# A change to a kernel

A Trainium2 kernel in raw Bass. Each change is traced through the code before it is run; then its result is given, and at the end why.

## The inputs

From the reference program:

~~~python
kernel_name = 'mk_xattn_ffn_d4_seqx_r8_81a8c9'
~~~

The reference program's inputs, by name, type and shape:

~~~text
x: float32 [8, 128, 512]
ctx_4096: float32 [8, 128, 512]
itok_BxS2_0_2047: int32 [8, 128]
mask_1x1xSxS2_ff0: float32 [1, 1, 128, 128]
L0_xattn_Wq: float32 [512, 512]
L0_xattn_Wk: float32 [512, 128]
L0_xattn_Wv: float32 [512, 128]
L0_xattn_Wo: float32 [512, 512]
L0_ffn_gate_t: int32 [1792, 512]
L0_ffn_up_t: int32 [1792, 512]
L0_ffn_down_t: int32 [512, 1792]
L0_ffn_gate_s: float32 [1792]
L0_ffn_up_s: float32 [1792]
L0_ffn_down_s: float32 [512]
L1_xattn_Wq: float32 [512, 4096]
L1_xattn_Wk: float32 [512, 1024]
L1_xattn_Wv: float32 [512, 1024]
L1_xattn_Wo: float32 [4096, 512]
L1_xattn_q_norm_w: float32 [128]
L1_xattn_k_norm_w: float32 [128]
L1_ffn_router_w: float32 [8, 512]
L1_ffn_router_b: float32 [8]
L1_ffn_A: float32 [8, 16, 512]
L1_ffn_Bm: float32 [8, 512, 16]
L2_xattn_Wq: float32 [512, 512]
L2_xattn_Wk: float32 [512, 128]
L2_xattn_Wv: float32 [512, 128]
L2_xattn_Wo: float32 [512, 512]
L2_ffn_W_gate: float32 [512, 8]
L2_ffn_b_gate: float32 [8]
L2_ffn_W_e: float32 [8, 512, 512]
L2_ffn_b_e: float32 [8, 512]
L3_xattn_q_proj_w: float32 [4096, 512]
L3_xattn_k_proj_w: float32 [1024, 512]
L3_xattn_v_proj_w: float32 [1024, 512]
L3_xattn_o_proj_w: float32 [512, 4096]
L3_xattn_q_norm_w: float32 [128]
L3_xattn_k_norm_w: float32 [128]
L3_ffn_base_w: float32 [512, 512]
L3_ffn_base_b: float32 [512]
L3_ffn_A: float32 [64, 512]
L3_ffn_B: float32 [16, 512, 64]
L3_ffn_router_w: float32 [16, 512]
~~~

## The kernel

This version passes the check below. Parts that the changes do not touch are left out, as marked.

~~~python
from contextlib import ExitStack
import numpy as np
import concourse.bass as bass
from concourse import mybir
F32 = mybir.dt.float32
F16 = mybir.dt.float16
BF16 = mybir.dt.bfloat16
I32 = mybir.dt.int32
U32 = mybir.dt.uint32
ALU = mybir.AluOpType
ACT = mybir.ActivationFunctionType
AXX = mybir.AxisListType.X
P = 128
B = 8
S = 128
# ... lines 16 to 19 left out
HPG = 4
ND = 16
# ... lines 22 to 29 left out
UNSCALE = 1.0 / WSCALE
QKV = DC * (HPG * P) + DC * 2 * P
WOUT = HPG * D
MAX_SCALE = 64.0
# ... lines 34 to 42 left out
for _name, _n in (("ident", P), ("max_head", HPG), ("iota", 16), ("gate_s", FC), ("up_s", FC),
# ... lines 44 to 48 left out
def weight_items():
    items, qkv, out = [], 0, 0
    def a(name, i, n, scaled=True):
        nonlocal qkv
        items.append((name, i, n, "qkv", qkv, scaled))
        qkv += 1
    def o(name, i, n, scaled=True):
        nonlocal out
        items.append((name, i, n, "out", out, scaled))
# ... lines 58 to 79 left out
        a("w_ffn2", e, 2048)
    a("w_qkv3", 0, QKV)
    for g in range(1, G):
        a("w_qkv3", g, QKV)
        o("w_out3", g, WOUT)
    a("w_ffn3a", 0, 2048 + 320)
    o("w_ffn3b", 0, 2048)
    a("w_ffn3b", 1, 2048)
    return items
ITEMS = weight_items()
NUMBER = {(name, i): k for k, (name, i, *_rest) in enumerate(ITEMS)}
PIECES = 4
# ... lines 92 to 98 stand in the diff
def piece_of(k, p):
    w = ITEMS[k][2] // PIECES
    return slice(p * w, (p + 1) * w)
CTX_AT = {0: (1,), 3: (2,), 4: (3,), 6: (4, 5), 7: (6, 7)}
# ... lines 103 to 109 stand in the diff
def ffn0_pieces(v):
    j, q = divmod(v, 4)
    if j + 1 < FP:
        k = NUMBER["w_ffn0", j + 1]
        if q < 2:
            return [(k, 2 * q), (k, 2 * q + 1)]
        return [(NUMBER["w_ffn0d", j], p) for p in range(PIECES)] if q == 2 else []
    if q == 0:
        return [(NUMBER["w_ffn0d", j], p) for p in range(PIECES)]
    return [(NUMBER["w_qkv1", 0], 2 * q - 2), (NUMBER["w_qkv1", 0], 2 * q - 1)] if q < 3 else []
def ffn2_tile(r):
    return (r // B, r % B) if r < 6 * B else (6 + r % 2, (r - 6 * B) // 2)
# ... lines 122 to 147 left out
TILES, LATE = (2, 1), (0, 1)
# ... lines 149 to 157 left out
NARROW_LOADS = [{b: NUMBER[item] + 2 for item, b in t.items()} for t in (
# ... lines 159 to 173 left out
def build(nc, ins, out):
    ctx = ExitStack()
    with ctx:
        def sb(name, shape, dt):
            return ctx.enter_context(nc.sbuf_tensor(name, [P] + shape, dt))
# ... lines 179 to 217 left out
        w_comb = sb("w_comb", [2], F32)
        masked = sb("masked", [HPG * S], F32)
        bd_hi, bd_lo = sb("bd_hi", [2, 4 * HPG * S], F16), sb("bd_lo", [2, 4 * HPG * S], F16)
        qh_hi, qh_lo = bd_hi, bd_lo
        ctx_raw = [expert_b[:, 2 * h:2 * h + 2, :] for h in range(4)]
        rope_ab = sb("rope_ab", [2, D], F32)
        rope_flat = rope_ab[:, :, :].rearrange("p a b -> p (a b)")
        rope_a, rope_b = rope_ab[:, 0, :], rope_ab[:, 1, :]
        ropek_a, ropek_b = sb("ropek_a", [P], F32), sb("ropek_b", [P], F32)
        posf = sb("posf", [B], F32)
        angle, turns, red = (sb(n, [B, 2, 8], F32) for n in ("angle", "turns", "red"))
# ... lines 229 to 235 stand in the diff
        max_parts = sb("max_parts", [4 * P], F16)
        max_slots = max_parts[:, :].rearrange("p (c s m j h t) -> p s j t m c h", s=4, m=2, j=2, h=HPG, t=2)[:, 3, 0]
        bd_flat = bd_lo[:, :, :].rearrange("p a b -> p (a b)")
        q_home = [bd_hi[:, 0, :], bd_hi[:, 1, :], bd_flat[:, 2048:4096]]
        k_home = [bd_flat[:, 0:1024], bd_flat[:, 1024:2048], kT[:, :, :].rearrange("p a b -> p (a b)")]
        def qst(b):
            return q_home[b % 3]
        def kst(b):
            return k_home[b % 3].rearrange("p (c m t) -> p c m t", c=4, m=2)
        def max_rows(b):
            return q_home[b % 3][96:128, :].rearrange("p (c h t) -> p h c t", c=4, h=HPG)
        q_parts = hid_flat[:, :].bitcast(F16)
        p16 = hid_flat[:, :].bitcast(F16)
        def p_part(part, h, tiles):
            at = part * tiles * HPG * S
            return p16[:, at:at + tiles * HPG * S].rearrange("p (j h t) -> p j h t", j=tiles, h=HPG)[:, :, h, :]
        def p_turned_slot(s, tiles):
            return 0 if tiles == 2 else s % 2 * 2 * HPG * S
        def p_turned_part(s, part, j, tiles):
            at = p_turned_slot(s, tiles) + (part * tiles + j) * HPG * S
            return pT_flat[:, at:at + HPG * S]
# ... lines 257 to 288 left out
        def q_bank(p):
            return bank[S0 if p in (1, 3) else Q]
# ... lines 291 to 298 left out
        bank = [ctx.enter_context(nc.psum_tensor(f"bank{i}", [P, 512], F32)) for i in range(8)]
        Q, KV, S0, S1, PT0, PT1, O, Y = range(8)
        def ln_bank(n, b):
            return bank[(O, Y, S1)[b % 3] if n == 0 else (Q, KV, S0)[b % 3] if n in (1, 5) and b < 6 else 4 + b % 4]
        def ln_slot(n, b):
            return (xn_slot if n in (1, 3, 4, 5, 7) or n == 0 and b < 2 else flow_slot)[b % 4]
        def gate_unit(v):
            j, ch, hf = v // 4, v // 2 % 2, v % 2
            return (j, hf, ch) if j in (0, FP - 1) else (j, ch, hf)
        def down_bank(r):
            return bank[DOWN_BANK[DOWN_LATE.index(r)] if r in DOWN_LATE else 4 + r % 4]
        def s_bank(b, g):
            return bank[(S0, KV, PT0, PT1)[g % 4] if b == 0 else (S0, KV if g < 4 else Q)[g % 2]]
        def o_bank(t):
            return bank[(S1, O, Y)[t % 3]]
        def halves16(q):
            return bank[q][:, :].bitcast(F16)
        def c(name):
            a, b = COLS[name]
            return const[:, a:b]
        ident = c("ident")
        def landed(k, p):
            src = raw[:, k % 2, 0:ITEMS[k][2]]
            if not ITEMS[k][5] and ITEMS[k][0] != "w_ffn0d":
                src = src.bitcast(I32)
            return src[:, piece_of(k, p)], WSCALE if ITEMS[k][5] else 1.0
# ... lines 325 to 350 left out
        (nb_projq, nb_proj, nb_maxT, nb_oT, nb_out) = (
            sem("nb_" + n) for n in ("projq", "proj", "maxT", "oT", "outp"))
# ... lines 353 to 356 left out
        (nb_vlo, nb_rope_q, nb_rope_k, nb_qlo, nb_klo, nb_max_hi, nb_max_lo, nb_max_rows, nb_inv, nb_on, nb_olo,
         nb_y, ng_max) = (
            sem(n) for n in ("nb_vlo", "nb_rope_q", "nb_rope_k", "nb_qlo", "nb_klo", "nb_max_hi", "nb_max_lo",
                             "nb_max_rows", "nb_inv", "nb_on", "nb_olo", "nb_y", "ng_max"))
        nb_max_rows_act, k_zero = sem("nb_max_rows_act"), sem("k_zero")
# ... lines 362 to 374 left out
        def _(sp):
# ... lines 376 to 400 left out
            def turn_probs(n, s):
# ... lines 402 to 405 left out
                at = p_turned_slot(s, TILES[n])
                sp.wait_ge(w_phi, U + 1)
                sp.dma_start_transpose(pT_flat[:, at:at + runs * S].rearrange("p (r t) -> p r t", r=runs),
                                       p16[:, 0:runs * S]).then_inc(w_turned_hi, 16)
                at += runs * S
                sp.wait_ge(w_plo, U + 1)
                sp.dma_start_transpose(pT_flat[:, at:at + runs * S].rearrange("p (r t) -> p r t", r=runs),
                                       p16[:, runs * S:2 * runs * S]).then_inc(w_turned, 16)
            def turn_narrow(n, b):
# ... lines 415 to 419 left out
                sp.wait_ge(nb_qparts if n == 0 else nb_qlo, b + 1)
# ... lines 421 to 468 left out
        def _(pool):
            def ones(n):
# ... lines 471 to 474 left out
                for m in range(2):
                    op = pool.memset(k_part_slots[:, 3, m], MAX_SCALE)
# ... lines 477 to 483 left out
            def ctx_low(b):
                pool.wait_ge(ctx_hi_split, b + 1)
                pool.tensor_tensor(ctxT_lo[:, :, b * S:(b + 1) * S], expert_b[:, b, :].rearrange("p (c t) -> p c t", c=DC),
                                   ctxT_hi[:, :, b * S:(b + 1) * S], ALU.subtract).then_inc(ctx_split, 1)
            def roped_q(b):
                pool.wait_ge(nb_rope_q, b + 1)
                if b:
                    pool.wait_ge(nb_qparts, b)
                pool.tensor_tensor(qn[:, :], rope_a, rope_b, ALU.add).then_inc(nb_qn, 1)
            def roped_k(b):
                pool.wait_ge(nb_rope_k, b + 1)
                if b:
                    pool.wait_ge(nb_kparts, b)
                pool.tensor_tensor(kn[:, 0:P], ropek_a[:, :], ropek_b[:, :], ALU.add).then_inc(nb_kn, 1)
            def q_lo(b):
                pool.wait_ge(nb_qhi, b + 1)
                pool.tensor_tensor(q_part_slots[:, 1], qn[:, :].rearrange("p (m c d) -> p m c d", m=2, d=ND),
                                   q_part_slots[:, 0], ALU.subtract).then_inc(nb_qparts, 1)
            def k_lo(b):
# ... lines 503 to 508 stand in the diff
                if j >= 4:
                    pool.wait_ge(ng_attn, J - 3)
                p32, hi, lo = p_ring(j)
                pool.tensor_tensor(lo, p32, hi, ALU.subtract).then_inc(ng_plo, 1)
            def narrow(n, rope):
                if rope:
                    roped_q(0)
                    roped_k(0)
                    q_lo(0)
                    k_lo(0)
                for j in range(-G, UNITS):
                    b, g = divmod(j, G)
                    f, p = b + 1, b + 2
                    if rope and b == -1 and g in CTX_AT:
                        for t in CTX_AT[g]:
                            ctx_low(t)
                    if j >= 0:
                        probs_lo(n, j)
                    if rope and g == 2 and p < B:
# ... lines 528 to 533 stand in the diff
                        k_lo(p)
            ones(0)
            zeros(0)
            pool.memset(max_parts[:, :], 0.0)
            pool.wait_ge(raw_loaded[0], 16)
            src, scale = landed(0, 1)
            hi, lo = split_to(0, 1)
            scaled = rope_flat[:, 0:QKV // PIECES]
            pool.tensor_scalar(scaled, src, scale, 1.0, ALU.mult, ALU.mult).then_inc(first_scaled, 1)
            pool.wait_ge(first_scaled, 1)
            pool.wait_ge(hi_split, 2)
            pool.tensor_tensor(lo, scaled, hi, ALU.subtract).then_inc(first_low, 1)
            ctx_low(0)
            pool.wait_ge(const_loaded, 16)
            pool.tensor_copy(ident_16[:, :], ident)
# ... lines 549 to 553 left out
            pool.tensor_tensor(wgate2_lo[:, :], wgate2[:, :], wgate2_hi[:, :], ALU.subtract).then_inc(wgate2_split, 1)
# ... lines 555 to 562 left out
        def _(pe):
# ... lines 564 to 601 left out
            def narrow(n, name, filler):
# ... lines 603 to 607 left out
                def proj_q(b, chunks):
                    if chunks[0] == 0:
                        pe.wait_ge(ln_lo, 2 * n * 2 * B + b + 1)
                        if b:
                            pe.wait_ge(nb_rope_q if n == 0 else nb_qlo, b)
                        if b >= 3:
                            pe.wait_ge(ng_max, (n * B + b - 1) * G)
                    mm = passes(bank[Q][:, :], [(xnT_hi[:, k, tok(b)], xnT_lo[:, k, tok(b)], wqh[:, k, :], wql[:, k, :])
# ... lines 616 to 618 left out
                def proj_kv(b, chunks=(0, 1, 2, 3)):
                    if n == 0 and chunks[0] == 0:
                        pe.wait_ge(ctx_split, b + 1)
                    if b and chunks[0] == 0:
                        pe.wait_ge(ng_max, (n * B + b - 1) * G + (6 if b == 1 else 4))
                        pe.wait_ge(nb_vlo, n * B + b)
                        if n == 1:
                            pe.wait_ge(nb_klo, b)
                    mm = passes(bank[KV][:, 0:256], [(ctxT_hi[:, k, tok(b)], ctxT_lo[:, k, tok(b)], wkh[:, k, :],
                                                      wkl[:, k, :]) for k in chunks], start=chunks[0] == 0,
                                stop=chunks[-1] == 3)
                    if chunks[-1] == 3:
                        mm.then_inc(nb_proj, 1)
                    if b == B - 1 and chunks[-1] == 3:
                        pe.wait_ge(nb_proj, (n + 1) * B)
                        pe.sem_inc(qkv_used, 1)
                def scores(b, e):
                    BB = n * B + b
                    J = BB * G + e
                    if e == 0:
# ... lines 639 to 641 left out
                        if b:
                            pe.wait_ge(nb_max_rows, BB)
                            pe.wait_ge(nb_max_rows_act, BB)
                    if n == 1 and b == 0 and e == 2:
                        pe.wait_ge(ln_lo, 4 * n * B + 6)
                    if b == 0 and e >= 4:
                        pe.wait_ge(ng_max, J - 3)
                    elif b:
                        pe.wait_ge(ng_max, J - 1)
                    if 1 <= b < B - 1 and e == 5:
                        pe.wait_ge(nb_rope_q if n == 0 else nb_qlo, b + 2)
                    ch, two = divmod(e, 2)
                    for i in range(2):
                        at = (ch * HPG + 2 * two + i) * P
                        mm = pe.matmul(s_bank(b, e)[:, i * 256:(i + 1) * 256], qst(b)[:, at:at + P],
                                       kst(b)[:, ch].rearrange("p m t -> p (m t)"), start=True, stop=True)
                    mm.then_inc(ng_scores, 1)
                def turn_max(b):
                    pe.wait_ge(nb_max_lo, n * B + b + 1)
                    if b == 0:
                        pe.wait_ge(nb_rope_q if n == 0 else nb_qlo, 2)
                    for to in (S0, Q):
                        for ch in range(4):
                            mm = pe.transpose(halves16(to)[:, ch * P:(ch + 1) * P], max_parts[:, ch * P:(ch + 1) * P],
                                              ident_16[:, :])
                    mm.then_inc(nb_maxT, 1)
                def turned_scores(j):
                    b, g = divmod(j, G)
                    if g == 0:
                        pe.wait_ge(nb_max_rows, n * B + b + 1)
                        pe.wait_ge(nb_max_rows_act, n * B + b + 1)
                    if j >= 2:
                        pe.wait_ge(ng_exp, n * UNITS + j - 1)
                    m, ch = divmod(g, 4)
                    pe.matmul(bank[PT0 + j % 2][:, :], kst(b)[:, ch, m, :], qst(b)[:, ch * 512:(ch + 1) * 512],
                              start=True, stop=True).then_inc(ng_turned, 1)
                def attend(j):
                    b, g = divmod(j, G)
                    BB = n * B + b
                    pe.wait_ge(ng_plo, n * UNITS + j + 1)
# ... lines 682 to 692 left out
                    for h in range(HPG):
                        at = (g % 4 * HPG + h) * (ND + 1)
                        mm = passes(o_bank(2 * b + g // 4)[:, at:at + ND + 1],
# ... lines 696 to 717 left out
                def early(b):
# ... lines 719 to 722 left out
                    if b == 5 and n == 1:
                        proj_kv(0)
                if n == 0:
# ... lines 726 to 730 left out
                    proj_kv(0)
                else:
                    normed(4, early)
                for j in range(-G, UNITS + 4):
# ... lines 735 to 739 left out
                        for e in scores_at(f, g)[:1]:
                            scores(f, e)
                    if 2 <= j <= UNITS + 1:
                        attend(j - 2)
                    if g in PROJ_Q_AT and p < B:
                        proj_q(p, PROJ_Q_AT[g])
                    if n == 0 and b == -1 and g in (1, 3, 4):
                        for t in {1: (2, 3), 3: (4, 5), 4: (6, 7)}[g]:
                            turn_tile(0, t)
                    if f < B:
                        for e in scores_at(f, g)[1:]:
# ... lines 751 to 758 stand in the diff
                        out_proj(b - 1, OUT_PROJ_AT[g])
                    if b == B - 1 and g >= 3:
                        turn_tile(4 * n + 1, g - 3)
                    if b == B and g < 3:
                        filler(g)
                    if g == 3 and b == B:
                        out_proj(b - 1, (0, 1, 2, 3))
            def gate_up(v, parts=(0, 1)):
                j, ch, hf = gate_unit(v)
                slot = ITEMS[NUMBER["w_ffn0", j]][4] % 2
                if v % 4 == 0 and parts[0] == 0:
# ... lines 770 to 772 left out
                for part in parts:
                    a = part * 1024 + ch * 512
# ... lines 775 to 789 left out
            def ffn0():
                def down_proj(j, b):
# ... lines 792 to 805 left out
                    mm = passes(down_bank(r)[:, :],
                                [(hid_hi[:, j % 2, ch, tok(b)], hid_lo[:, j % 2, ch, tok(b)],
                                  wo_hi[:, slot, ch * 512:(ch + 1) * 512],
                                  wo_lo[:, slot, ch * 512:(ch + 1) * 512]) for ch in range(2)])
# ... lines 810 to 847 left out
            def wide(n, ln, name, tiles):
                par_a, par_o = ITEMS[NUMBER["w_qkv" + name, 0]][4] % 2, ITEMS[NUMBER["w_out" + name, 0]][4] % 2
                width = tiles * S
                def scores(U, s):
# ... lines 852 to 855 left out
                    for h in range(HPG):
                        bk, at = divmod(h * width, 512)
                        q = slice(h * 512 + b * S, h * 512 + (b + 1) * S)
                        mm = passes(bank[S0 + bk][:, at:at + width],
# ... lines 860 to 1001 left out
            def turn_mixed(n, b, chunks):
# ... lines 1003 to 1005 left out
                for k in range(chunks):
                    at = bank[b % 2 if n == 0 else k // 4]
                    mm = pe.transpose(at[:, k % 4 * P:(k % 4 + 1) * P], mixed[:, b % 2, k * P:(k + 1) * P], ident)
# ... lines 1009 to 1136 left out
        def _(act):
            def high(k, p):
# ... lines 1139 to 1146 left out
                src, scale = landed(k, p)
                act.activation(split_to(k, p)[0], src, ACT.Copy, scale=scale).then_inc(hi_split, 1)
            def inverse_roots(n, g):
# ... lines 1150 to 1153 left out
                act.activation(ln_r0[:, lo:hi], ln_log[:, lo:hi], ACT.Exp, scale=-0.5).then_inc(ln_act, 1)
            def tile_high(n, b):
                act.wait_ge(ln_T, n * B + b + 1)
                act.activation(xnT_hi[:, :, b * S:(b + 1) * S],
                               ln_bank(n, b)[:, :].rearrange("p (c t) -> p c t", c=DC), ACT.Copy).then_inc(ln_hi, 1)
            def flow_norm(n, g):
                lo, hi = LN_GROUPS[n][g]
                act.wait_ge(ln_shift, flow_link(n, g) + 1)
                for b in range(lo, hi):
                    if b >= 4:
                        act.wait_ge(ln_T, n * B + b - 3)
                    act.activation(flow_slot[b % 4], x[:, b, :], ACT.Identity, bias=ln_b[:, b:b + 1],
                                   scale=ln_r[:, b:b + 1]).then_inc(ln_norm, 1)
# ... lines 1167 to 1172 left out
            def ctx_high(b):
                act.wait_ge(ctx_loaded[b // 2], 16)
                act.activation(ctxT_hi[:, :, b * S:(b + 1) * S], expert_b[:, b, :].rearrange("p (c t) -> p c t", c=DC),
                               ACT.Copy).then_inc(ctx_hi_split, 1)
            def narrow(n, rope):
                def q_part(b):
# ... lines 1179 to 1181 left out
                    if rope:
                        act.wait_ge(nb_qn, b + 1)
                        src, scale = qn[:, :], 1.0
                    else:
                        act.wait_ge(nb_projq, BB + 1)
                        src, scale = bank[Q][:, :], 0.25 * UNSCALE
                    for slot in (0, 2):
                        op = act.activation(q_part_slots[:, slot], src.rearrange("p (m c d) -> p m c d", m=2, d=ND), ACT.Copy,
                                            scale=scale)
                    op.then_inc(nb_qhi, 1)
                def k_part(b):
                    BB = n * B + b
                    if b:
                        act.wait_ge(nb_kturned, 16 * BB)
                    else:
                        act.wait_ge(nb_kzero, n + 1)
                    if rope:
                        act.wait_ge(nb_kn, b + 1)
                        src, scale = kn[:, 0:P], 1.0
                    else:
                        src, scale = bank[KV][:, 0:P], UNSCALE
                    for slot in (0, 1):
                        op = act.activation(k_part_slots[:, slot], src.rearrange("p (m c d) -> p m c d", m=2, d=ND), ACT.Copy,
                                            scale=scale)
                    op.then_inc(nb_khi, 1)
                def v_part(b):
                    BB = n * B + b
                    act.wait_ge(nb_proj, BB + 1)
                    if rope:
                        act.wait_ge(nb_rope_k, b + 1)
                    if b >= 4:
                        act.wait_ge(ng_attn, (BB - 3) * G)
                    act.activation(vn_hi[:, b % 4, :, 0:ND], bank[KV][:, P:2 * P].rearrange("p (g d) -> p g d", d=ND), ACT.Copy,
                                   scale=UNSCALE).then_inc(nb_vhi, 1)
# ... lines 1216 to 1224 stand in the diff
                    if J == 0:
                        act.wait_ge(ln_T, B)
                    if j >= 4:
                        act.wait_ge(ng_plo, J - 3)
                        act.wait_ge(ng_attn, J - 3)
                    p32, hi, lo = p_ring(j)
                    act.activation(p32, bank[PT0 + j % 2][:, :], ACT.Exp)
                    act.activation(hi, bank[PT0 + j % 2][:, :], ACT.Exp).then_inc(ng_exp, 1)
                def out_hi(b):
                    act.wait_ge(nb_oT, n * B + b + 1)
                    if b:
                        act.wait_ge(nb_out, n * B + b)
                    act.activation(oT_hi[:, :], o_bank(2 * b + 1)[:, :], ACT.Copy).then_inc(nb_ohi, 1)
                q_part(0)
                v_part(0)
                k_part(0)
# ... lines 1241 to 1243 left out
                for j in range(-G, UNITS + 4):
                    b, g = divmod(j, G)
                    f, p = b + 1, b + 2
                    if n == 0 and b == -1:
# ... lines 1248 to 1255 left out
                        if g == 2:
                            flow_norm(0, 3)
                        if g == 3:
                            tile_high(0, 4)
                            tile_high(0, 5)
                            ctx_high(2)
                            ctx_high(3)
                        if g == 5:
                            tile_high(0, 6)
                            tile_high(0, 7)
                            for t in range(4, B):
# ... lines 1267 to 1279 stand in the diff
                        q_part(p)
                    ln = 4 * n + 1
                    if b == B - 1:
                        if g == 1:
                            inverse_roots(ln, 0)
                        if g >= 3:
                            tile_high(ln, g - 3)
                        if g == 4:
                            inverse_roots(ln, 1)
                    if b == B and g == 0:
                        tile_high(ln, 5)
                    if b == B and g == 1:
                        inverse_roots(ln, 2)
                    for k, pc in narrow_pieces(n, j):
                        high(k, pc)
# ... lines 1295 to 1300 left out
            def gate(v):
                j, ch, hf = gate_unit(v)
# ... lines 1303 to 1305 left out
                cc = 2 * j + ch
                act.activation(silu[:, v % 2, :], bank[2 * (v % 2)][:, :], ACT.Silu,
                               scale=c("gate_s")[:, cc:cc + 1]).then_inc(f0_silu, 1)
# ... lines 1309 to 1318 left out
            def wide(n, tiles):
                width = tiles * S
                nr = 4 + tiles
                def queries(p):
# ... lines 1323 to 1325 left out
                    act.activation(squares[:, 0:512], q_bank(p)[:, :], ACT.Square, scale=UNSCALE)
                    act.activation(sq_hi, q_bank(p)[:, :], ACT.Square, scale=UNSCALE).then_inc(w_sqq, 1)
                    act.activation(qh_hi[:, p // 4 % 2, p % 4 * 512:(p % 4 + 1) * 512], q_bank(p)[:, :], ACT.Copy,
                                   scale=w_comb[:, n:n + 1]).then_inc(w_qhi, 1)
                def root(chain, lo, hi):
                    act.activation(rms_log[:, lo:hi], rms_a[:, lo:hi], ACT.Ln).then_inc(w_log, 1)
                    act.wait_ge(w_log, n * CHAINS + chain)
                    act.activation(rms_r0[:, lo:hi], rms_log[:, lo:hi], ACT.Exp, scale=-0.5).then_inc(w_rms0, 1)
# ... lines 1334 to 1336 left out
                def keys_hi(u, chain):
# ... lines 1338 to 1341 left out
                    for j in range(tiles):
                        op = act.activation(k16[:, u % 2, j * P:(j + 1) * P], kv_bank(u)[:, 2 * j * P:(2 * j + 1) * P], ACT.Copy,
                                            scale=rms_r[:, (u - 2) % 8, 4 + j:5 + j])
                    op.then_inc(w_khi, 1)
                def keys_of(u):
# ... lines 1347 to 1350 left out
                    act.activation(v_hi[:, u % 4, 0:width].rearrange("p (j s) -> p j s", j=tiles), kv[:, :, P:2 * P],
                                   ACT.Copy, scale=UNSCALE).then_inc(w_vhi, 1)
# ... lines 1353 to 1384 left out
                def step(s):
# ... lines 1386 to 1389 left out
                    def soft():
                        if s < UNITS:
# ... lines 1392 to 1394 left out
                            for h in range(HPG):
                                bk, at = divmod(h * width, 512)
                                if tiles == 2:
                                    src, scale = bank[S0 + bk][:, at:at + width], rms_r[:, ring + h, s % 4:s % 4 + 1]
                                else:
                                    src, scale = masked[:, h * S:(h + 1) * S], 1.0
                                op = act.activation(probs[:, par, h * width:(h + 1) * width], src, ACT.Exp,
                                                    bias=negmax[:, par, h:h + 1], scale=scale, accum_out=total[:, par, h:h + 1])
# ... lines 1403 to 1410 left out
                    def roots():
                        if has_k or has_q:
# ... lines 1413 to 1419 left out
                            act.activation(rms_r0[:, lo:hi], rms_log[:, lo:hi], ACT.Exp, scale=-0.5).then_inc(w_rms0, 1)
                    def out_hi():
                        if 1 <= s - LATE[n] <= UNITS:
# ... lines 1423 to 1425 left out
                            act.activation(oT_hi[:, :], bank[O][:, :], ACT.Copy).then_inc(w_ohi, 1)
                    def probs_hi():
                        if s < UNITS:
# ... lines 1429 to 1431 left out
                            for h in range(HPG):
                                pr = probs[:, par, h * width:(h + 1) * width].rearrange("p (j t) -> p j t", j=tiles)
                                op = act.activation(p_part(0, h, tiles), pr, ACT.Copy, scale=inv_total[:, par, h:h + 1])
# ... lines 1435 to 1462 left out
            def router(n, E, low, soft):
                if n == 2:
                    for q in range(2):
                        act.wait_ge(rt_done, B + q + 2)
                        act.activation(down[:, 4 * q:4 * q + 4, 0:low], quad(q)[:, :, E:E + low], ACT.Copy,
                                       scale=0.5 * UNSCALE).then_inc(rt_copy, 1)
                elif low:
                    for b in range(B):
                        act.wait_ge(rt_done, n * B + b + 1)
                        act.activation(down[:, b, 0:low], bank[b][:, E:E + low], ACT.Copy, scale=0.5 * UNSCALE).then_inc(rt_copy, 1)
# ... lines 1473 to 1475 left out
            def mix(n, chunks):
                for b in range(B):
# ... lines 1478 to 1480 left out
                    for k in range(0, chunks, 4):
                        w = min(4, chunks - k) * P
                        src = bank[b % 2 if n == 0 else k // 4]
                        op = act.activation(mixT(n, b)[0][:, k * P:k * P + w], src[:, 0:w], ACT.Copy)
                    op.then_inc(mx_hi, 1)
            def ffn2():
                def relu(r):
# ... lines 1488 to 1493 left out
                    act.activation(hid[:, r % 2, :], ytmp[:, r % 2, :], ACT.Relu, scale=route[:, b, e:e + 1]).then_inc(e_relu, 1)
# ... lines 1495 to 1532 left out
        def _(dve):
            def low(k, p):
                dve.wait_ge(hi_split, PIECES * k + p + 1)
                src, scale = landed(k, p)
                hi, lo = split_to(k, p)
                op = dve.scalar_tensor_tensor(lo, src, scale, hi, ALU.mult, ALU.subtract)
                if p == PIECES - 1:
                    op.then_inc(split_done, 1)
            def scale_down(j):
                k = NUMBER["w_ffn0d", j]
                dve.wait_ge(raw_loaded[k % 2], 16 * (k // 2 + 1))
                src = raw[:, k % 2, 0:1024].rearrange("p (c n) -> p c n", c=2)
                dve.scalar_tensor_tensor(src, src.bitcast(I32), WSCALE, c("down_s").unsqueeze(1).broadcast_to([P, 2, D]),
                                         ALU.mult, ALU.mult).then_inc(down_scaled, 1)
            def newton(x_, r0, t, r, done, at):
                dve.tensor_tensor(t, r0, r0, ALU.mult).then_inc(done, 1)
                dve.wait_ge(done, at + 1)
                dve.scalar_tensor_tensor(t, t, -0.5, x_, ALU.mult, ALU.mult).then_inc(done, 1)
                dve.wait_ge(done, at + 2)
# ... lines 1552 to 1574 left out
            def norm_tile(n, b):
# ... lines 1576 to 1581 left out
                dve.tensor_scalar(slot, x[:, b, :], mv[:, b, 0:1], ln_r[:, b:b + 1], ALU.subtract,
# ... lines 1583 to 1587 left out
            def low_part(n, b):
                dve.wait_ge(ln_hi, n * B + b + 1)
                dve.tensor_tensor(xnT_lo[:, :, b * S:(b + 1) * S], ln_bank(n, b)[:, :].rearrange("p (c t) -> p c t", c=DC),
                                  xnT_hi[:, :, b * S:(b + 1) * S], ALU.subtract).then_inc(ln_lo, 1)
# ... lines 1592 to 1638 left out
            def narrow(n, rope):
                def heads(ap, h):
                    return ap.rearrange("p (h d) -> p h d", h=h)
                def q_part(b):
                    BB = n * B + b
                    if rope:
# ... lines 1645 to 1648 left out
                        products(heads(bank[Q][:, :], 32), heads(rope_a, 32), heads(rope_b, 32), cs, sn, 32, nb_rope_q)
                    else:
                        dve.wait_ge(nb_qhi, BB + 1)
                        for m in range(2):
                            op = dve.scalar_tensor_tensor(q_part_slots[:, 1, m], heads(bank[Q][:, m * 256:(m + 1) * 256], 16),
                                                          0.25 * UNSCALE, q_part_slots[:, 0, m], ALU.mult, ALU.subtract)
                        op.then_inc(nb_qlo, 1)
# ... lines 1656 to 1667 left out
                def kv_low(b):
                    BB = n * B + b
                    dve.wait_ge(nb_vhi, BB + 1)
                    if not rope:
                        dve.wait_ge(nb_khi, BB + 1)
                    dve.scalar_tensor_tensor(vn_lo[:, b % 4, :, 0:ND], heads(bank[KV][:, P:2 * P], G), UNSCALE,
                                             vn_hi[:, b % 4, :, 0:ND], ALU.mult, ALU.subtract).then_inc(nb_vlo, 1)
                    if not rope:
                        for m in range(2):
                            op = dve.scalar_tensor_tensor(k_part_slots[:, 2, m], heads(bank[KV][:, m * 64:(m + 1) * 64], 4), UNSCALE,
                                                          k_part_slots[:, 0, m], ALU.mult, ALU.subtract)
                        op.then_inc(nb_klo, 1)
# ... lines 1680 to 1709 stand in the diff
                    BB = n * B + b
                    t = 2 * BB + half
                    dve.wait_ge(ng_attn, BB * G + 4 * half + 4)
                    o = o_bank(2 * b + half)[:, 0:16 * (ND + 1)].rearrange("p (h d) -> p h d", h=16)
                    dve.reciprocal(inv_total_n[:, half, :], o[:, :, ND]).then_inc(nb_inv, 1)
                    dve.wait_ge(nb_inv, t + 1)
                    if BB:
                        dve.wait_ge(nb_oT, BB)
                    dve.tensor_tensor(heads(on[:, half * 256:(half + 1) * 256], 16), o[:, :, 0:ND],
                                      inv_total_n[:, half, :].unsqueeze(2).broadcast_to([P, 16, ND]), ALU.mult).then_inc(nb_on, 1)
                def out_lo(b):
                    dve.wait_ge(nb_ohi, n * B + b + 1)
                    dve.tensor_tensor(oT_lo[:, :], o_bank(2 * b + 1)[:, :], oT_hi[:, :], ALU.subtract).then_inc(nb_olo, 1)
# ... lines 1723 to 1729 left out
                if rope:
# ... lines 1731 to 1738 left out
                kv_low(0)
                for j in range(-G, UNITS + 5):
# ... lines 1741 to 1743 left out
                        tile_stats(6, x_loaded[3], 16)
                        tile_stats(7, x_loaded[3], 16)
                        variances(0, 3)
                        flow_roots(0, 2)
                    if g == 0 and b >= 2:
                        add(b - 2)
                    if g == 1 and b >= 1:
                        normalise(b - 1, 1)
                    if not rope and g == 3 and p < B:
                        q_part(p)
                    if f < B:
# ... lines 1755 to 1761 stand in the diff
                        if g in (2, 3, 4):
                            low_part(0, 2 * g - 2)
                            low_part(0, 2 * g - 1)
                    if rope and g == 1 and p < B:
                        q_part(p)
                    if g == (4 if b < B else 3) and b >= 1:
                        out_lo(b - 1)
                    if rope and g == 6 and p < B:
# ... lines 1770 to 1778 stand in the diff
                        if g == 0:
                            variances(ln, 0)
                        if g == 1:
                            roots(ln, 0)
                            norm_tile(ln, 0)
                            variances(ln, 1)
                        if 2 <= g <= 4:
                            norm_tile(ln, g - 1)
                        if g == 5:
                            roots(ln, 1)
                        if g in (5, 6):
                            norm_tile(ln, g - 1)
                        if g >= 3:
                            low_part(ln, g - 3)
                    if b == B and g == 0:
                        low_part(ln, 5)
                    if b == B and g == 1:
                        variances(ln, 2)
                        roots(ln, 2)
                        norm_tile(ln, 6)
                    if b == B and g == 3:
                        low_part(ln, 6)
                        if n == 0:
# ... lines 1802 to 1808 stand in the diff
                norm_tile(ln, 7)
                low_part(ln, 7)
            def hidden(v):
                j, ch, hf = gate_unit(v)
                cc = 2 * j + ch
                dve.wait_ge(f0_silu, v + 1)
                if v == 0:
                    dve.wait_ge(ln_T, B + 7)
                if v >= 2:
                    dve.wait_ge(f0_split, v - 1)
                dve.scalar_tensor_tensor(hid[:, v % 2, :], bank[2 * (v % 2) + 1][:, :], c("up_s")[:, cc:cc + 1],
# ... lines 1820 to 1824 left out
                dve.tensor_copy(hid_hi[:, j % 2, ch, where], hid[:, v % 2, :]).then_inc(f0_split_hi, 1)
                dve.wait_ge(f0_split_hi, v + 1)
                dve.tensor_tensor(hid_lo[:, j % 2, ch, where], hid[:, v % 2, :], hid_hi[:, j % 2, ch, where],
                                  ALU.subtract).then_inc(f0_split, 1)
# ... lines 1829 to 1872 left out
            def wide(n, tiles, eps):
# ... lines 1874 to 1880 left out
                def values_low(s):
                    kv = kv_bank(s)[:, 0:tiles * 256].rearrange("p (j s) -> p j s", j=tiles)
                    v = (s + 2) % 4
                    dve.scalar_tensor_tensor(v_lo[:, v, 0:width].rearrange("p (j s) -> p j s", j=tiles),
                                             kv[:, :, P:2 * P], UNSCALE,
                                             v_hi[:, v, 0:width].rearrange("p (j s) -> p j s", j=tiles),
                                             ALU.mult, ALU.subtract).then_inc(w_vlo, 1)
                def queries(p):
                    dve.wait_ge(w_sqq, n * UNITS + p + 1)
                    dve.tensor_tensor(sq_lo, squares[:, 0:512], sq_hi, ALU.subtract).then_inc(w_sqlo, 1)
                    dve.wait_ge(w_qhi, n * UNITS + p + 1)
                    piece = slice(p % 4 * 512, (p % 4 + 1) * 512)
                    dve.scalar_tensor_tensor(qh_lo[:, p // 4 % 2, piece], q_bank(p)[:, :], w_comb[:, n:n + 1],
                                             qh_hi[:, p // 4 % 2, piece], ALU.mult, ALU.subtract).then_inc(w_qlo, 1)
                def keys_low(s):
                    dve.wait_ge(w_khi, n * UNITS + s + 3)
                    for j in range(tiles):
                        op = dve.scalar_tensor_tensor(k16[:, s % 2, (tiles + j) * P:(tiles + j + 1) * P],
                                                      kv_bank(s)[:, 2 * j * P:(2 * j + 1) * P], rms_r[:, s % 8, 4 + j:5 + j],
                                                      k16[:, s % 2, j * P:(j + 1) * P], ALU.mult, ALU.subtract)
# ... lines 1901 to 1937 left out
                def step(s):
# ... lines 1939 to 1942 left out
                    def maxima():
                        if s < UNITS:
# ... lines 1945 to 1948 left out
                            if tiles == 2:
                                for k in range(2):
                                    op = dve.tensor_reduce(rawmax[:, 2 * k:2 * k + 2],
                                                           bank[S0 + k][:, :].rearrange("p (h t) -> p h t", h=2), AXX, ALU.max,
# ... lines 1953 to 1956 left out
                            else:
                                for h in range(HPG):
                                    op = dve.scalar_tensor_tensor(masked[:, h * S:(h + 1) * S], bank[S0][:, h * S:(h + 1) * S],
# ... lines 1960 to 1978 left out
                    def out_lo():
                        if 1 <= s - LATE[n] <= UNITS:
                            dve.wait_ge(w_ohi, U - LATE[n])
                            dve.tensor_tensor(oT_lo[:, :], bank[O][:, :], oT_hi[:, :], ALU.subtract).then_inc(w_olo, 1)
                    def probs_lo():
                        if s < UNITS:
# ... lines 1985 to 1987 left out
                            for h in range(HPG):
                                pr = probs[:, par, h * width:(h + 1) * width].rearrange("p (j t) -> p j t", j=tiles)
                                op = dve.scalar_tensor_tensor(p_part(1, h, tiles), pr, inv_total[:, par, h:h + 1],
                                                              p_part(0, h, tiles), ALU.mult, ALU.subtract)
# ... lines 1992 to 2047 left out
            def router(n, E, bias, low, soft, eps):
# ... lines 2049 to 2068 left out
                if soft:
                    route_link(dve.tensor_reduce(rmax[:, :], lg, AXX, ALU.max))
                    route_link(dve.tensor_tensor(rprob[:, :, 0:E], lg, rmax[:, :].unsqueeze(2).broadcast_to([P, B, E]),
                                                 ALU.subtract))
# ... lines 2073 to 2104 left out
            def mix(n, E, R, scale):
# ... lines 2106 to 2118 left out
                def mixed_low(b):
                    dve.wait_ge(mx_hi, n * B + b + 1)
                    hi, lo = mixT(n, b)
                    for k in range(0, chunks, 4):
                        w = min(4, chunks - k) * P
                        src = bank[b % 2 if n == 0 else k // 4]
                        op = dve.tensor_tensor(lo[:, k * P:k * P + w], src[:, 0:w], hi[:, k * P:k * P + w], ALU.subtract)
                    op.then_inc(mx_lo, 1)
                def add(b):
# ... lines 2128 to 2131 left out
                    dve.scalar_tensor_tensor(x[:, b, :], y, scale, x[:, b, :], ALU.mult, ALU.add).then_inc(mx_add, 1)
# ... lines 2133 to 2223 left out
def lay_out(a):
# ... lines 2225 to 2245 left out
    d["w_ffn0"] = np.stack([np.concatenate([_chunks(w[:, (2 * j + ch) * P:(2 * j + ch + 1) * P]) for w in (gt, ut)
                                            for ch in range(2)], 1) for j in range(FP)])
# ... lines 2248 to 2258 left out
    cols = {
        "ident": np.eye(P), "max_head": (row >= 96) & (row % 16 < 8) & (row // 2 % HPG == np.arange(HPG)), "iota": np.broadcast_to(np.arange(16), (P, 16)),
# ... lines 2261 to 2266 left out
    return {k: np.ascontiguousarray(v) for k, v in d.items()}
def make(nc, arrays):
    ins = {}
    for name, v in arrays.items():
# ... lines 2271 to 2273 left out
def kernel(**inputs):
# ... lines 2275 to 2277 left out
    arrays = lay_out({k: np.asarray(v) for k, v in inputs.items()})
    make(nc, arrays)
    r = run_bass_kernel_spmd(nc, [{f"in_{k}_dram": v for k, v in arrays.items()}], core_ids=[0])
    return np.ascontiguousarray(r.results[0]["out_0_dram"].transpose(1, 0, 2))
~~~

## The check

Each version is built for the chip and then run in the instruction-level simulator with its race detector on. The run must end, and the outputs must be finite and agree with the reference within bounds. A version can fail by a data race, a semaphore race, a deadlock, NaN or inf, wrong values, a read of memory that it has not written, or a refusal by the build. The simulator fills memory that was never written with NaN and refuses most reads of bytes that still belong to an earlier tile.

## Change 1, to the kernel above

~~~diff
--- before.py
+++ after.py
@@ -92,7 +92,8 @@
 SCORES_AT = {2: (0, 1), 3: (2, 3), 4: (4, 5), 5: (6,), 6: (7,)}
 FIRST_SCORES_AT = {2: (0, 1), 3: (2, 3), 4: (4, 5), 5: (6, 7)}
 PROJ_Q_AT = {0: (0,), 1: (1, 2, 3)}
-PROJ_KV_AT = {5: (0,), 6: (1, 2, 3)}
+PROJ_KV_AT = {4: (0,), 5: (1,), 6: (2, 3)}
+FIRST_KV_AT = {5: (0,), 6: (1, 2, 3)}
 OUT_PROJ_AT = {6: (0,), 7: (1, 2, 3)}
 def scores_at(f, g):
     return (SCORES_AT if f else FIRST_SCORES_AT).get(g, ())
@@ -103,7 +104,7 @@
 def narrow_pieces(n, j):
     items = ((NUMBER["w_out0", 0], NUMBER["w_ffn0", 0]) if n == 0 else
              (NUMBER["w_out2", 0], NUMBER["w_ffn2", 0]))
-    for k, at in zip(items, ((-3, -2, -1, 0), (23, 24, 31, 32)) if n == 0 else ((-3, -2, 0, 1), (22, 25, 26, 29))):
+    for k, at in zip(items, ((-3, -2, 5, 6), (21, 22, 29, 30))):
         if j in at:
             return [(k, at.index(j))]
     return []
@@ -229,7 +230,7 @@
         trig = sb("trig", [B, 2, 8], F32)
         cosw, sinw = sb("cosw", [B, ND], F32), sb("sinw", [B, ND], F32)
         inv_total_n = sb("inv_total_n", [2, 16], F32)
-        negmax_n = sb("negmax_n", [32], F32)
+        negmax_n, max_scaled = sb("negmax_n", [32], F32), sb("max_scaled", [32], F32)
         hid = sb("hid", [2, D], F32)
         hid_flat = hid[:, :, :].rearrange("p a b -> p (a b)")
         ident_16 = sb("ident_16", [P], F16)
@@ -503,6 +504,11 @@
                 pool.wait_ge(nb_khi, b + 1)
                 pool.tensor_tensor(k_part_slots[:, 2], kn[:, 0:P].rearrange("p (m c d) -> p m c d", m=2, d=ND),
                                    k_part_slots[:, 0], ALU.subtract).then_inc(nb_kparts, 1)
+            def max_lo(n, b):
+                BB = n * B + b
+                pool.wait_ge(nb_max_hi, BB + 1)
+                src = max_scaled[:, :].rearrange("p (m c h) -> p m c h", m=2, c=4)
+                pool.tensor_tensor(max_slots[:, 1], src, max_slots[:, 0], ALU.subtract).then_inc(nb_max_lo, 1)
             def probs_lo(n, j):
                 J = n * UNITS + j
                 pool.wait_ge(ng_exp, J + 1)
@@ -528,6 +534,8 @@
                         roped_q(p)
                     if rope and g == 4 and p < B:
                         q_lo(p)
+                    if g == 5 and f < B:
+                        max_lo(n, f)
                     if rope and g == 5 and p < B:
                         roped_k(p)
                     if rope and g == 7 and p < B:
@@ -751,8 +759,9 @@
                             scores(f, e)
                     if g == (2 if b < B else 2) and b >= 1:
                         out_T(b - 1)
-                    if g in PROJ_KV_AT and p < B:
-                        proj_kv(p, PROJ_KV_AT[g])
+                    kv_at = PROJ_KV_AT if p > 1 else FIRST_KV_AT
+                    if g in kv_at and p < B:
+                        proj_kv(p, kv_at[g])
                     if g == 7 and f < B:
                         turn_max(f)
                     if g in OUT_PROJ_AT and 1 <= b < B:
@@ -1216,9 +1225,8 @@
                 def spread_max(b):
                     act.wait_ge(nb_maxT, n * B + b + 1)
                     src = halves16(Q)[96:128, 0:512].rearrange("p (c t) -> p c t", c=4)
-                    for h in (2, 3):
-                        op = act.activation(max_rows(b)[:, h], src, ACT.Copy, scale=c("max_head")[96:128, h:h + 1])
-                    op.then_inc(nb_max_rows_act, 1)
+                    act.activation(max_rows(b)[:, 3], src, ACT.Copy,
+                                   scale=c("max_head")[96:128, 3:4]).then_inc(nb_max_rows_act, 1)
                 def soft(j):
                     J = n * UNITS + j
                     act.wait_ge(ng_turned, J + 1)
@@ -1267,13 +1275,16 @@
                                 ctx_high(t)
                     if not rope and g == 2 and p < B:
                         q_part(p)
+                    if g == 7 and p < B:
+                        v_part(p)
+                        if not rope:
+                            k_part(p)
                     if 0 <= j < UNITS:
                         soft(j)
+                    if rope and g == 7 and p < B:
+                        k_part(p)
                     if g == 7 and f < B:
                         spread_max(f)
-                    if g == 7 and p < B:
-                        v_part(p)
-                        k_part(p)
                     if g == (4 if b < B else 3) and b >= 1:
                         out_hi(b - 1)
                     if rope and g == 4 and p < B:
@@ -1680,30 +1691,25 @@
                 def row_max(b, g):
                     BB = n * B + b
                     dve.wait_ge(ng_scores, BB * G + g + 1)
-                    if g == 0 and BB:
-                        dve.wait_ge(nb_max_lo, BB)
                     ch, two = divmod(g, 2)
                     at = ch * HPG + 2 * two
                     dve.tensor_reduce(negmax_n[:, :].rearrange("p (m h) -> p h m", m=2)[:, at:at + 2, :],
                                       s_bank(b, g)[:, :].rearrange("p (i m t) -> p i m t", i=2, m=2), AXX, ALU.max,
                                       negate=True).then_inc(ng_max, 1)
-                def max_halves(b):
+                def max_hi(b):
                     BB = n * B + b
                     dve.wait_ge(ng_max, (BB + 1) * G)
                     if BB:
                         dve.wait_ge(nb_maxT, BB)
+                        dve.wait_ge(nb_max_lo, BB)
                     src = negmax_n[:, :].rearrange("p (m c h) -> p m c h", m=2, c=4)
-                    dve.tensor_scalar(max_slots[:, 0], src, 1 / MAX_SCALE, None, ALU.mult).then_inc(nb_max_hi, 1)
-                    dve.wait_ge(nb_max_hi, BB + 1)
-                    for m in range(2):
-                        op = dve.scalar_tensor_tensor(max_slots[:, 1, m], src[:, m], 1 / MAX_SCALE, max_slots[:, 0, m],
-                                                      ALU.mult, ALU.subtract)
-                    op.then_inc(nb_max_lo, 1)
+                    dve.tensor_scalar(max_slots[:, 0], src, 1 / MAX_SCALE, None, ALU.mult)
+                    dve.tensor_scalar(max_scaled[:, :], negmax_n[:, :], 1 / MAX_SCALE, None, ALU.mult).then_inc(nb_max_hi, 1)
                 def spread_max(b):
                     BB = n * B + b
                     dve.wait_ge(nb_maxT, BB + 1)
                     src = halves16(S0)[96:128, 0:512].rearrange("p (c t) -> p c t", c=4)
-                    for h in (0, 1):
+                    for h in (0, 1, 2):
                         op = dve.tensor_scalar(max_rows(b)[:, h], src, c("max_head")[96:128, h:h + 1], None, ALU.mult)
                     op.then_inc(nb_max_rows, 1)
                 def normalise(b, half):
@@ -1755,7 +1761,7 @@
                         for e in scores_at(f, g):
                             row_max(f, e)
                             if e == G - 1:
-                                max_halves(f)
+                                max_hi(f)
                     if n == 0 and b == -1:
                         if g == 1:
                             flow_roots(0, 3)
@@ -1770,9 +1776,11 @@
                         k_rope(p)
                     if g == 7 and 0 <= b < B:
                         normalise(b, 0)
+                    if not rope and g == 6 and p < B:
+                        kv_low(p)
                     if g == 6 and f < B:
                         spread_max(f)
-                    if g == 6 and p < B:
+                    if rope and g == 6 and p < B:
                         kv_low(p)
                     ln = 4 * n + 1
                     if b == B - 1:
@@ -1802,7 +1810,7 @@
                             hidden(0)
                     if g == 4 and b == B:
                         add(b - 1)
-                    for k, pc in narrow_pieces(n, j - 1):
+                    for k, pc in narrow_pieces(n, j - 2):
                         low(k, pc)
                 variances(ln, 3)
                 roots(ln, 3)
~~~

### Trace

1. Hunks in order.
- PROJ_KV_AT becomes {4,5,6}, with FIRST_KV_AT for p = 1: bank KV, PE.
- narrow_pieces: ACT and DVE positions of the w_out and w_ffn splits; raw, hi_split, split_done.
- max_scaled: new SBUF fp32 [128, 32].
- Pool max_lo(n, b): reads max_scaled and max_slots[:,0], writes max_slots[:,1], increments nb_max_lo; called at g == 5.
- PE picks kv_at by p.
- ACT spread_max: only h = 3 from bank Q.
- ACT v_part (and k_part without rope) move before soft(j); the rope k_part moves after soft and before spread_max.
- DVE row_max loses its nb_max_lo wait; max_halves becomes max_hi; spread_max covers h = 0, 1, 2 from S0.
- DVE kv_low(p) without rope goes before spread_max.
- DVE low lags by j - 2 instead of j - 1.

2. Does the earlier proj_kv overwrite KV while scores sit there? s_bank for b > 0 is `(S0, KV if g < 4 else Q)[g % 2]`, so KV holds e = 1 and 3. proj_kv(2) opens at b = 0, g = 4 and waits `ng_max, (n * B + b - 1) * G + 4` = 12 for n = 0: maxima e = 0..3 of tile 1 are done. Scores 4 and 5 go to S0 and Q, 6 and 7 likewise, so the group opened at g = 4 and closed at g = 6 meets no other score in KV. For p = 1 tile 0 uses KV at e = 1 and 5; FIRST_KV_AT keeps g = 5 and the wait is 6. The last, p = 7 at b = 5, waits 6*8 + 4 = 52. Old readers of KV are covered by nb_vlo and, for n = 1, nb_klo; with rope, v_part waits nb_rope_k before nb_vhi, so nb_vlo covers the rope reads too. KV stays ordered.

3. Are all chunks still issued once and in order? Chunks (0,), (1,), (2, 3) have start only with 0 and stop only with 3; nb_proj increments once, at g = 6. For p = 2, `ctx_split` must be 3, reached from Pool's ctx_low in b = -1. Nothing is starved.

4. Shapes of max_lo. max_parts has 512 columns; s=4, m=2, j=2, h=4, t=2 give 128, so c = 4. max_slots is [P, t, m, c, h]; max_slots[:,1] is [P, 2, 4, 4], three free dims. max_scaled viewed (m c h) is [P, 2, 4, 4]. roped q_lo on Pool uses the same rank, and the operands are all SBUF, as needed since GpSimd lacks PSUM. negmax_n is written as (m h) with 16 per m, equal to (m c h). The values are scaled/64 minus the fp16 hi, as before.

5. Who writes max_scaled before the read? DVE's second tensor_scalar, which carries `.then_inc(nb_max_hi, 1)`; the first, writing max_slots[:,0], is without an increment. The Trainium skill calls VectorE's queue strict FIFO and says the next op does not start until the pipe empties, so the later increment follows the first write. Neither of the two reads the other's output. Both read negmax_n after `ng_max, (BB + 1) * G`.

6. Reuse of these buffers. max_hi(b+1) overwrites max_scaled and max_slots[:,0] after nb_maxT >= BB and nb_max_lo >= BB. Tile 1: BB = 1, both waits at 1. Pool's max_slots[:,1] write follows nb_max_hi, itself behind nb_maxT, so the previous transpose has read it. At n = 1, b = 0 both waits are 8, reached by tile 7 of n = 0.

7. The removed wait in row_max: does row_max(f+1, 0) overwrite negmax_n while max_hi still reads it? Between them DVE runs spread_max(f), which waits nb_maxT >= BB + 1; that needs nb_max_lo, which needs nb_max_hi. The read is complete through that chain. The question is answered by `dve.wait_ge(nb_maxT, BB + 1)`.

8. Pool blocking at g = 5 on a max_hi that DVE runs at g = 6 for f > 0: a cycle? max_hi needs scores(f, 7) at PE g = 6. PE up to there runs attend of g = 3, needing plo of g = 3; Pool has issued probs_lo through g = 5 before max_lo. turned_scores of g = 6 needs exp of g = 4, soft of g = 6 needs plo of g = 2. At g = 7 PE needs attend(5), whose plo is done, then turn_max, fed by Pool. roped_k(p) follows max_lo and waits nb_rope_k, given by DVE k_rope at g = 6 after max_hi. For b = -1, max_hi(0) is at DVE g = 5; it needs none of the later ctx_low calls. No cycle.

9. ACT order at g = 7. With rope: v_part waits nb_proj (PE g = 6) and nb_rope_k (DVE g = 6, before DVE's spread_max), then soft(7), whose exp releases Pool probs_lo(7), then k_part, which waits nb_kn from Pool g = 5. Pool k_lo at g = 7 then gets nb_khi. Without rope: DVE kv_low(p) at g = 6 waits nb_vhi and nb_khi; ACT gives both at the start of g = 7, after soft(6), which needs only turned(6), plo(2) and attend(2). k_part waits nb_kturned for the preceding tile, already turned for its scores. It closes for b = -1 too: p = 1 waits for tile 0's turns only.

10. spread_max heads: h = 0, 1, 2 on DVE from S0, h = 3 on ACT from Q; all four rows are written and both semaphores still count one per tile. turn_max fills both banks with all four chunks. scores(e = 0) and turned_scores(g = 0) still wait both.

11. Piece positions. w_out: ACT high at j = -3, -2, 5, 6 and DVE low at -1, 0, 7, 8. Its first use, out_proj(0) at b = 1, g = 6, is j = 14, later than 8. w_ffn: high 21, 22, 29, 30; low 23, 24, 31, 32, and DVE's range reaches UNITS + 4. hi_split targets stay monotonic.

12. Can a load on SP be held by the later split? split_done of w_out moves from j = 1 (n = 0) to j = 8, and NARROW_LOADS issues item k + 2 at some b. If that load precedes turn_narrow of tile 1, the scores of tile 1 at j = 2 would never come; after turn_narrow(1) it is harmless, since DVE reaches j = 8 with tiles up to 1 turned. The table and the SP loop are left out. The same holds for w_ffn0's raw_loaded at ACT j = 21 instead of 23. The printed lines show no cycle.

13. Space grows by 128 bytes per partition. Weighing: every new cross-engine access has its wait. The riskiest new access is Pool's read of max_scaled and max_slots[:,0], closed by `pool.wait_ge(nb_max_hi, BB + 1)`, with its overwrite closed by `dve.wait_ge(nb_max_lo, BB)`. The remaining doubt is a deadlock through the unprinted load table. The forecast is a pass.

Verdict before the run: it passes the check (chance of passing: 77 in 100).

### Result

The version passed the check. It also gave the right result on a Trainium2 chip.

## Why change 1 passed

A near version failed with a data race:

~~~text
PsumBankConflict: PSUM bank conflict (core 0): Activation READ(bank2) and the earlier DVE READ(bank2) both use PSUM bank 2, partitions 96-127, and nothing orders them: the earlier instruction is DVE instruction #104 and engine Activation is only synchronized with DVE instructions through #101.
[cut]
~~~

From that version to this one:

~~~diff
--- before.py
+++ after.py
@@ -667,7 +667,10 @@
                 def turn_max(b):
                     pe.wait_ge(nb_max_lo, n * B + b + 1)
-                    for ch in range(4):
-                        mm = pe.transpose(halves16(S0)[:, ch * P:(ch + 1) * P], max_parts[:, ch * P:(ch + 1) * P],
-                                          ident_16[:, :])
+                    if b == 0:
+                        pe.wait_ge(nb_rope_q if n == 0 else nb_qlo, 2)
+                    for to in (S0, Q):
+                        for ch in range(4):
+                            mm = pe.transpose(halves16(to)[:, ch * P:(ch + 1) * P], max_parts[:, ch * P:(ch + 1) * P],
+                                              ident_16[:, :])
                     mm.then_inc(nb_maxT, 1)
                 def turned_scores(j):
@@ -1222,5 +1225,5 @@
                 def spread_max(b):
                     act.wait_ge(nb_maxT, n * B + b + 1)
-                    src = halves16(S0)[96:128, 0:512].rearrange("p (c t) -> p c t", c=4)
+                    src = halves16(Q)[96:128, 0:512].rearrange("p (c t) -> p c t", c=4)
                     act.activation(max_rows(b)[:, 3], src, ACT.Copy,
                                    scale=c("max_head")[96:128, 3:4]).then_inc(nb_max_rows_act, 1)
~~~

The split maxima are read by two engines with no wait between them. Both `spread_max` functions wait only for `nb_maxT`, then ACT reads them for row 3 while DVE reads them for rows 0, 1 and 2, all on partitions 96-127.

What keeps them apart is the bank. DVE reads `halves16(S0)` (bank 2) and ACT reads `halves16(Q)` (bank 0). `for to in (S0, Q):` in `turn_max` fills both before the last transpose increments `nb_maxT`. The near version transposed only into S0, and ACT also read S0. Its message names ACT and DVE reads of bank 2, partitions 96-127, unordered; DVE #104 is likely a DVE `spread_max` read.

The rule comes from the message and from the Trainium skill's PSUM page: two engines on one bank and quadrant collide, reads against reads included. Change 1 moves h = 2 to DVE but keeps each engine on its own bank.

The duplicate copy in Q also needs Q to be free. For tile 0, `pe.wait_ge(nb_rope_q if n == 0 else nb_qlo, 2)` covers that; for 1 <= b < B - 1, the wait at `e == 5` covers the query projection in Q, and for every b >= 1 `pe.wait_ge(nb_max_lo, n * B + b + 1)` covers the scores in Q.

The new Pool handoff is closed by `pool.wait_ge(nb_max_hi, BB + 1)` and, for overwrites, by `dve.wait_ge(nb_max_lo, BB)` and `nb_maxT`.

The trace in hindsight. The forecast was right. Step 10 came nearest, noting S0 for DVE and Q for ACT, but it checked coverage of rows and did not say that the separate banks prevent a collision; steps 6 to 9 close the handoff and the order.

Step 5 is false where it says "the next op does not start until the pipe empties": the same Trainium skill page adds that a next op that is not held starts earlier, and that the DRAIN is not a data-visibility fence. No fault followed: the simulator accepted the pair and the chip result was right.

Step 12 rested on the left-out load table and SP loop; the run settles that doubt, with no deadlock. Other counts, such as 12, 52, j = 14 and 128 bytes, hold on recount.

To carry over. When work on one PSUM result is redistributed between two engines that wait on the same semaphore, check that each reads its own bank or that a wait orders the two, reads against reads included, and that a second bank, if used, is free when it is filled.
